# A change to a kernel

A Trainium2 kernel in raw Bass. Each change is traced through the code before it is run; then its result is given, and at the end why.

## The inputs

From the reference program:

~~~python
kernel_name = 'mk_flamingo_gated_d2_seqx_r8_c8ef26'
~~~

The reference program's inputs, by name, type and shape:

~~~text
x: float32 [64, 64, 128]
ctx_2048: float32 [64, 64, 256]
mask_BxS2_if0: int32 [64, 64]
g_xattn: float32 [2]
g_ffn: float32 [2]
L0_xattn_w_qkv: float32 [384, 128]
L0_xattn_w_proj: float32 [128, 128]
L0_xattn_b_proj: float32 [128]
L0_ffn_gate_w: float32 [128, 8]
L0_ffn_sh_gate: float32 [128, 256]
L0_ffn_sh_up: float32 [128, 256]
L0_ffn_sh_down: float32 [256, 128]
L0_ffn_rt_gate: float32 [8, 128, 256]
L0_ffn_rt_up: float32 [8, 128, 256]
L0_ffn_rt_down: float32 [8, 256, 128]
L1_xattn_W_in: float32 [128, 128]
L1_xattn_b_in: float32 [128]
L1_xattn_g_res: float32 [128]
L1_xattn_g_init: float32 [256]
L1_ffn_router_w: float32 [8, 128]
L1_ffn_router_b: float32 [8]
L1_ffn_expert_w: float32 [8, 128, 128]
L1_ffn_expert_b: float32 [8, 128]
~~~

## The kernel

This version passes the check below. Parts that the changes do not touch are left out, as marked.

~~~python
from contextlib import ExitStack
import numpy as np
import concourse.bass as bass
from concourse import mybir
F32 = mybir.dt.float32
F16 = mybir.dt.float16
BF16 = mybir.dt.bfloat16
I32 = mybir.dt.int32
U32 = mybir.dt.uint32
ALU = mybir.AluOpType
ACT = mybir.ActivationFunctionType
AX = mybir.AxisListType
ds = bass.ds
P = 128
CREDIT = 2
TURN = 4
EPS = 1e-5
class Tile:
    def __init__(self, n, turn=None, unroll=TURN):
        self.n, self.turn = n, turn
        self.t = n if turn is None else n + unroll * turn
        self.pair = n // 2 if turn is None else n // 2 + unroll // 2 * turn
        self.quad = n // 4 if turn is None else n // 4 + turn
        self.par, self.slot = n % 2, n % 4
    def cols(self, width):
        return ds(self.t * width, width)
    def done(self, per_tile=1, event=0):
        return (self.t + CREDIT) * per_tile + event + 1
    def freed(self, per_tile=1, event=0, back=None):
        back = CREDIT * per_tile if back is None else back
        return (self.t + CREDIT) * per_tile + event + 1 - back
    def quad_done(self, per_quad=1, event=0):
        return (self.quad + 1) * per_quad + event + 1
    def quad_freed(self, per_quad=1, event=0):
        return self.quad * per_quad + event + 1
def walk(eng, tiles, depth, step, before_loop=None, unroll=TURN):
    first = -(-depth // unroll) * unroll
    assert tiles % unroll == 0 and tiles > first
    def peeled(s):
        step(lambda lag: Tile(s - lag) if 0 <= s - lag < tiles else None)
    for s in range(first):
        peeled(s)
    if before_loop:
        before_loop()
    with eng.Fori(0, (tiles - first) // unroll) as turn:
        for k in range(unroll):
            step(lambda lag: Tile(first + k - lag, turn, unroll))
    for s in range(tiles, tiles + depth):
        peeled(s)
def walk_flat(tiles, depth, step):
    for s in range(tiles + depth):
        step(lambda lag: Tile(s - lag) if 0 <= s - lag < tiles else None)
def flamingo_gated_two_layers(nc, x, ctx_k, ctx_v_swapped, consts, gates, w_qkv, w_proj, b_proj, gate_w,
                              sh_gate_up, sh_down, rt_gate_up, rt_down, patch_mask, w_in, b_in, g_res, g_init,
                              router_w, router_b, expert_w, expert_b, out):
    NT = x.shape[1] // P
    D = P
    H, HD = 16, 8
    HG, G = 4, 4
    SEQ = 64
    E = 8
    FF = 256
    PAIRS = P // SEQ
    NS = (NT * P + E * (P - 1)) // P
    NS += -NS % TURN
    CT = 4
    NC = NT // CT
    LAGS = 6
    REGION = NT * P + P
    SPARE = NS - NT
    DW = D + 1
    AHEAD = 12
    with ExitStack() as ctx:
        def sb(name, shape, dt=F32):
            return ctx.enter_context(nc.sbuf_tensor(name, shape, dt))
        def sem(name):
            return ctx.enter_context(nc.semaphore(name))
        X = sb("X", [P, NT * D])
        CK = sb("CK", [P, NT * D])
        CV = sb("CV", [P, NT * D])
        VALL = sb("VALL", [P, NT * DW])
        CW = [P, P, P, P, E, E, NS, 1, SEQ, TURN * E, HG]
        CO = [sum(CW[:i]) for i in range(len(CW))]
        cst = sb("cst", [P, sum(CW)])
        identf, upper, ones, decay, exp_no, exp_no8, tile_start, patch_no, place_no, regions, in_group = (
            cst[:, o:o + w] for o, w in zip(CO, CW))
        ident16 = sb("ident16", [P, P], F16)
        halfneg = sb("halfneg", [P, 1])
        epsc = sb("epsc", [P, 1])
        gate = sb("gate", [P, 4])
        tgate = sb("tgate", [P, 4])
        wqkv = sb("wqkv", [P, 3 * D])
        wproj = sb("wproj", [P, D])
        bproj = sb("bproj", [P, D])
        st = sb("st", [P, 2, 6])
        mv = sb("mv", [P, 2, 2])
# ... lines 97 to 111 left out
        on = sb("on", [P, 2, D])
        onT = sb("onT", [P, 2, P])
        spare = stack.rearrange("p s w h c -> p (s w h c)").bitcast(F32)
        def twin(k):
            return spare[:, k * 2 * D:(k + 1) * 2 * D].rearrange("p (s d) -> p s d", s=2)
        XN2 = VALL.rearrange("p (t d) -> p t d", d=DW)
        XNT = sb("XNT", [P, NT * P])
        gatew = sb("gatew", [P, 64])
# ... lines 120 to 127 left out
        before = sb("before", [P, TURN, E], BF16)
# ... lines 129 to 133 left out
        places = sb("places", [P, NT], U32)
# ... lines 135 to 153 left out
        YS = sb("YS", [P, 4, D])
# ... lines 155 to 171 left out
        vv, nm, roots, shifts = (sb(n, [P, 2, 2]) for n in ("vv", "nm", "roots", "shifts"))
# ... lines 173 to 187 left out
        DP = CV
# ... lines 189 to 195 left out
        ROWS = E * REGION + SPARE * P
        sorted_x = nc.dram_tensor("sorted_x", (ROWS, DW), F32).ap()
        sorted_y = nc.dram_tensor("sorted_y", (NS * P, D), F32).ap()
        plugs = nc.dram_tensor("plugs", (NT * PAIRS, SEQ), F32).ap()
        PS = ctx.enter_context(nc.psum_tensor("PS", [P, 8, 512], F32))
        def hi_twice(par, w):
            at = stack[:, par, w, :, 0:16 if w == 0 else 32].rearrange("p h (c d) -> p h c d", c=2)
            return at[:, :, :, 0:8]
        def twice_over(src):
            return src.unsqueeze(2).to_broadcast([P, H, 2, HD])
        def bank16(b):
            return PS[:, b, :].bitcast(F16)
        TILE_CHUNKS = [(0, 2), (2, 8), (8, NT)]
# ... lines 209 to 215 left out
        gates_ready = sem("gates_ready")
        names = ("stats moments normed var_eps rstd_ready bias_added hi_ready v_kept lo_ready "
                 "ctx_hi v_half ctx_stacked xnT_done qkv_done xnT_kept qk_turned ctx_turned q_kept q_spread "
                 "k_kept ctx_kept scored maxed max_turned max_kept scored_t exped v_spread averaged "
                 "o_kept o_turned recip_ready o_normed on_turned on_kept projected x_updated")
        S = {n: sem("a_" + n) for n in names.split()}
        shift_placed = [sem("a_shift_placed0"), sem("a_shift_placed1")]
        for n in "stats moments var_eps copied normed kept xnT_done xnT_kept routed".split():
            S["r_" + n] = sem("r_" + n)
        more_in = sem("more_in")
        mask_in = sem("mask_in")
        ends_here = sem("ends_here")
        ends_step = sem("ends_step")
        late_in = sem("late_in")
        late_ready = sem("late_ready")
        shd_ready = sem("shd_ready")
        bias_ready = sem("bias_ready")
        for n in "choice faded summed ranked placed score".split():
            S["k_" + n] = sem("k_" + n)
        rank_consts = sem("rank_consts")
        all_counted = sem("all_counted")
        sort_step = sem("sort_step")
        tails_known = sem("tails_known")
        places_known = sem("places_known")
        rows_known = sem("rows_known")
        texp_ready = sem("texp_ready")
        spare_zero = sem("spare_zero")
        tails_zero = sem("tails_zero")
        scattered = sem("scattered")
        for n in "gated lifted acted down added".split():
            S["h_" + n] = sem("h_" + n)
        xs_in = [sem(f"xs_in{c}") for c in range(4)]
        for n in "turned turned_kept lifted gated acted act_turned act_kept down kept".split():
            S["e_" + n] = sem("e_" + n)
        stored = [sem(f"stored{c}") for c in range(4)]
        y_in = [sem(f"y_in{c}") for c in range(NT // 4)]
        squared = sem("squared")
        sq_summed = sem("sq_summed")
        swap_in = sem("swap_in")
        crms_step = sem("crms_step")
        plug_step = sem("plug_step")
        plug_out = sem("plug_out")
        plug_in = sem("plug_in")
        for n in "hp_ready depooled dp_kept picked placed put".split():
            S["c_" + n] = sem("c_" + n)
        for n in ("x2 stats moments vars roots means shifts hn_ready hnT_done hnT_kept added mixed x3 stats2 moments2 "
                  "normed xnT_done xnT_kept routed choice spread mask_turned mask_kept masked "
                  "summed out_ready").split():
            S["l_" + n] = sem("l_" + n)
        out_done = sem("out_done")
        block = ctx.enter_context(nc.Block())
        def arrived(eng, sems, tile):
            if tile is not None and tile.turn is None:
                for c, (lo, _) in enumerate(TILE_CHUNKS):
                    if tile.n == lo:
                        eng.wait_ge(sems[c], 16)
                        eng.nop(nofuse=True)
        def quad_credit(eng, *entries):
            for name, per_quad in entries:
                eng.sem_inc(S[name], per_quad)
        def credit(eng, *entries):
            for name, per_tile in entries:
                eng.sem_inc(S[name], CREDIT * per_tile)
        @block.sync
        def _(sp):
            sp.dma_start(X[:, 0:2 * D], x[:, 0:2 * D]).then_inc(x_in[0], 16)
            sp.dma_start(cst[:], consts).then_inc(consts_in, 16)
            sp.dma_start(CK[:, 0:2 * D], ctx_k[:, 0:2 * D]).then_inc(ck_in[0], 16)
            sp.dma_start(wqkv[:], w_qkv).then_inc(weights_in, 16)
            sp.dma_start(gate[:], gates).then_inc(consts_in, 16)
# ... lines 286 to 297 left out
            def step(stage):
                a = stage(3)
                if a:
                    sp.wait_ge(S["max_kept"], a.done())
                    for hg in range(HG):
                        sp.dma_start(qbd[32 * hg + 24:32 * hg + 25, a.slot, :, hg, :],
                                     mT[HG * hg:HG * hg + G, a.par, :]).then_inc(shift_placed[a.par], 16)
# ... lines 305 to 313 left out
            def load_and_store(stage):
                l, d = stage(0), stage(7)
                if l:
                    if not (l.turn is None and l.n < 4):
                        sp.wait_ge(S["e_acted"], l.freed(back=4))
                    row = sp.value_load(rows_of[0:1, ds(l.t, 1)], min_val=0, max_val=ROWS - P)
                    sp.dma_start(xs[:, l.slot, :], sorted_x[ds(row, P)]).then_inc(xs_in[l.slot], 16)
                if d:
                    sp.wait_ge(S["e_kept"], d.done())
                    sp.dma_start(sorted_y[ds(d.t * P, P)], YS[:, d.slot, :]).then_inc(stored[d.slot], 16)
            walk(sp, NS, 7, load_and_store)
            def store_out(stage):
                o = stage(12)
                if o:
                    sp.wait_ge(S["l_out_ready"], o.done())
                    sp.dma_start(out[:, o.cols(D)], X[:, o.cols(D)]).then_inc(out_done, 16)
            walk(sp, NT, 12, store_out)
            sp.wait_ge(out_done, 16 * NT)
        @block.gpsimd
        def _(pool):
            credit(pool, ("rstd_ready", 1), ("var_eps", 1), ("bias_added", 1), ("v_spread", 1),
                   ("v_half", 1), ("r_copied", 1), ("r_var_eps", 1),
                   ("r_kept", 1))
            quad_credit(pool, ("k_score", 2), ("k_summed", 4))
            credit(pool, *((n, 1) for n in "l_x2 l_vars l_roots l_means l_shifts l_added".split()))
            pool.memset(halfneg[:], -0.5)
            pool.memset(epsc[:], EPS)
            pool.memset(two_eps[:, 0:1], EPS * EPS / (1 + EPS))
            pool.memset(two_eps[:, 1:2], EPS)
            pool.memset(minus[:], -1.0)
            pool.memset(halves[:], -0.5)
            pool.memset(stack[:], 0.0)
            pool.memset(vp[:], 1.0).then_inc(pool_consts, 1)
            pool.wait_ge(pool_consts, 1)
            pool.memset(stack[:, :, 1:3, :, 24:25], 1.0)
            pool.memset(zeros[:], 0.0).then_inc(pool_consts, 1)
            pool.wait_ge(pool_consts, 2)
            late_loads = ((shd, sh_down), (rdn, rt_down), (w1, expert_w), (winT, w_in), (gres, g_res),
                          (rw1, router_w), (rb1, router_b), (b1, expert_b),
                          *((ginit4[:, q * D:q * D + D], g_init) for q in range(CT)),
                          *((binB4[:, q * D:q * D + D], b_in) for q in range(CT)), (rgu, rt_gate_up))
            def step(stage):
                l, f, a, m, c, b, k, e, o = (stage(i) for i in (0, 1, 4, 7, 9, 12, 13, 14, 16))
                if m:
                    pool.wait_ge(S["r_moments"], m.done())
                    pool.tensor_tensor(ve2[:, m.par:m.par + 1], mv2[:, m.par, 1:2], epsc[:], ALU.add)\
                        .then_inc(S["r_var_eps"], 1)
                    pool.tensor_copy(mvr[:, ds(m.t, 1)], mv2[:, m.par, 0:1])
                    pool.wait_ge(S["r_var_eps"], m.done())
                    pool.tensor_tensor(rstdr[:, ds(m.t, 1)], ve2[:, m.par:m.par + 1], halfneg[:], ALU.pow)\
                        .then_inc(S["r_copied"], 1)
                if a:
# ... lines 366 to 370 left out
                    for half in range(2):
# ... lines 372 to 376 left out
                        pool.tensor_copy(vp[rows, a.par, half, :, 0:HD],
                                         XN2[rows, a.t, 0:D].rearrange("p (h d) -> p h d", h=H))
                        pool.tensor_copy(vp[rows, a.par, 1 - half, :, 0:HD],
                                         CV[rows, a.cols(D)].rearrange("p (h d) -> p h d", h=H))\
                            .then_inc(S["v_spread" if half else "v_half"], 1)
                    pool.wait_ge(S["v_spread"], a.done())
                if l:
                    pool.wait_ge(S["moments"], l.done())
                    pool.tensor_tensor(ve[:, l.par:l.par + 1], mv[:, l.par, 1:2], epsc[:], ALU.add)\
                        .then_inc(S["var_eps"], 1)
# ... lines 387 to 389 left out
                if f:
                    pool.wait_ge(S["normed"], f.done())
                    if f.turn is None and f.n == 0:
                        pool.wait_ge(weights_ready, 3)
                    xt = X[:, f.cols(D)]
                    pool.tensor_tensor(xt, xt, bproj[:], ALU.add).then_inc(S["bias_added"], 1)
                if c:
                    pool.wait_ge(S["r_normed"], c.done())
                    pool.tensor_copy(XN2[:, c.t, 0:D], xr[:, c.par, :]).then_inc(S["r_kept"], 1)
                if k and k.slot == 3:
                    pool.wait_ge(S["k_faded"], k.quad_done())
                    pool.tensor_scalar(den[:], faded[:], 1.0, None, ALU.add).then_inc(S["k_score"], 1)
                    pool.wait_ge(S["k_score"], k.quad_done(2, 0))
                    pool.tensor_tensor(XN2[:, 4 * k.quad:4 * k.quad + 4, D], den[:], minus[:, 0:1].to_broadcast([P, TURN]),
                                       ALU.pow).then_inc(S["k_score"], 1)
                if b and b.slot == 3:
                    if b.quad == 0:
                        pool.wait_ge(rank_consts, 1)
                    pool.wait_ge(S["k_choice"], b.quad_done(5, 4))
# ... lines 409 to 418 left out
                if o:
                    pool.wait_ge(S["k_placed"], o.quad_done(2, 1))
                    pool.wait_ge(S["k_score"], o.quad_done(2, 1))
                    pool.wait_ge(S["r_kept"], o.done())
                    pool.indirect_dma_start(out=sorted_x,
                                            out_offset=bass.IndirectOffsetOnAxis(ap=posu[:, o.t:o.t + 1], axis=0),
                                            in_=XN2[:, o.t, :], in_offset=None).then_inc(scattered, 16)
                if l and 2 <= l.n < 12:
                    for dst, src in late_loads[2 * l.n - 4:2 * l.n - 2]:
# ... lines 428 to 431 left out
            walk_flat(NT, 16, step)
            pool.wait_ge(late_in, 16 * 17)
            for w, k in ((rdn, 2), (ginit4, 1), (binB4, 1), (w1, 3)):
                pool.tensor_scalar(w[:], w[:], tgate[:, k:k + 1], None, ALU.mult).then_inc(late_ready, 1)
            pool.wait_ge(plug_step, 2)
            pool.dma_start(plugs, pm[:, 3, :]).then_inc(plug_out, 16)
            pool.wait_ge(plug_out, 16)
            pool.wait_ge(S["h_down"], Tile(NC - 1).done())
            for q in range(PAIRS):
                rows = slice(SEQ * q, SEQ * q + SEQ)
                pool.dma_start(plug[rows].rearrange("p (t s) -> p t s", t=NT),
                               plugs.rearrange("(t q) s -> q t s", q=PAIRS)[q:q + 1].to_broadcast([SEQ, NT, SEQ]))\
                    .then_inc(plug_in, 16)
            pool.wait_ge(sq_summed, 2 * NC + 2)
            for q in range(PAIRS):
                pool.dma_start(ssv[SEQ * q:SEQ * q + SEQ, 1, :], ssv[SEQ * (1 - q):SEQ * (2 - q), 0, :])\
                    .then_inc(swap_in, 16)
            pool.wait_ge(swap_in, 32)
            pool.tensor_tensor(crms[:], ssk[:], ssv[:, 1, :], ALU.add).then_inc(crms_step, 1)
            pool.wait_ge(crms_step, 1)
            pool.tensor_scalar(crms[:], crms[:], 0.5 / D, EPS, ALU.mult, ALU.add).then_inc(crms_step, 1)
            pool.wait_ge(crms_step, 2)
            pool.tensor_tensor(crms[:], crms[:], halfneg[:].to_broadcast([P, NT]), ALU.pow).then_inc(crms_step, 1)
            def gather(t):
                pool.indirect_dma_start(out=XN2[:, t, 0:D], out_offset=None, in_=sorted_y,
                                        in_offset=bass.IndirectOffsetOnAxis(ap=places[:, t:t + 1], axis=0))\
                    .then_inc(y_in[t // 4], 16)
            pool.wait_ge(places_known, 1)
            for done in stored:
                pool.wait_ge(done, 16 * (NS // 4))
            for t in range(AHEAD):
                gather(t)
            def last_step(stage):
                x, v, f, a = (stage(i) for i in (0, 2, 4, 6))
                if x:
                    if x.t + AHEAD < NT:
                        gather(x.t + AHEAD)
                    if x.slot == 0:
                        pool.wait_ge(y_in[x.quad], 64)
                    pool.tensor_tensor(X[:, x.cols(D)], X[:, x.cols(D)], XN2[:, x.t, 0:D], ALU.add)\
                        .then_inc(S["l_x2"], 1)
                if v or a:
                    turn = v.done() if v else a.done() + 4
                    both = slice(0 if v else 1, 2 if a else 1)
                    par = (v or a).par
                    if v:
                        pool.wait_ge(S["l_moments"], v.done())
                        pool.wait_ge(S["l_hn_ready"], v.freed())
                    if a:
                        pool.wait_ge(S["l_moments2"], a.done())
                        pool.wait_ge(S["l_normed"], a.freed())
                    pool.tensor_tensor(vv[:, par, both], mm[:, par, both, 1], two_eps[:, both], ALU.add)\
                        .then_inc(S["l_vars"], 1)
                    pool.tensor_tensor(nm[:, par, both], mm[:, par, both, 0], minus[:, both], ALU.mult)\
                        .then_inc(S["l_means"], 1)
                    pool.wait_ge(S["l_vars"], turn)
                    pool.tensor_tensor(roots[:, par, both], vv[:, par, both], halves[:, both], ALU.pow)\
                        .then_inc(S["l_roots"], 1)
                    pool.wait_ge(S["l_means"], turn)
                    pool.wait_ge(S["l_roots"], turn)
                    pool.tensor_tensor(shifts[:, par, both], nm[:, par, both], roots[:, par, both], ALU.mult)\
                        .then_inc(S["l_shifts"], 1)
                if f:
                    pool.wait_ge(S["l_hn_ready"], f.done())
                    if f.turn is None and f.n == 0:
                        pool.wait_ge(S["c_put"], Tile(NC - 1).done())
                    pool.tensor_tensor(X[:, f.cols(D)], X[:, f.cols(D)], DP[:, f.cols(D)], ALU.add)\
                        .then_inc(S["l_added"], 1)
            walk_flat(NT, 12, last_step)
        @block.scalar
        def _(act):
            credit(act, ("xnT_kept", 1), ("exped", 4), ("on_kept", 1), ("hi_ready", 1), ("v_kept", 1),
                   ("max_kept", 1), ("o_kept", 1), ("ctx_hi", 1), ("q_kept", 1), ("ctx_kept", 1),
                   ("r_xnT_kept", 1))
# ... lines 506 to 508 left out
            def ctx_hi(f):
                arrived(act, ck_in, f)
                act.wait_ge(S["ctx_turned"], f.freed())
                nc.scalar.copy(hi_twice(f.par, 2), twice_over(CK[:, f.cols(D)].rearrange("p (h d) -> p h d", h=H)))\
                    .then_inc(S["ctx_hi"], 1)
            def exp_chunk(b, j):
                act.wait_ge(S["scored_t"], b.done(4, j))
                act.wait_ge(S["averaged"], b.freed(4, j, back=4))
                nc.scalar.activation(pexp[:, j, :], PS[:, 2 + j % 2, :], ACT.Exp).then_inc(S["exped"], 1)
            def step(stage):
# ... lines 519 to 547 left out
                if f:
# ... lines 549 to 553 left out
                    last.then_inc(S["hi_ready"], 1)
                    nc.scalar.copy(XN2[:, ds(f.t, 1), 0:D], PS[:, 4, 3 * P:4 * P].unsqueeze(1)).then_inc(S["v_kept"], 1)
                if b:
                    exp_chunk(b, 2)
                if c:
                    act.wait_ge(S["r_routed"], c.freed())
                    act.wait_ge(S["r_xnT_done"], c.done())
                    nc.scalar.copy(xrT[:, c.par, :], PS[:, 6, 2 * P:3 * P])
                    nc.scalar.copy(XNT[:, c.cols(P)], PS[:, 6, 2 * P:3 * P]).then_inc(S["r_xnT_kept"], 1)
                if b:
                    exp_chunk(b, 3)
# ... lines 565 to 579 left out
            def shared_step(stage):
                c = stage(0)
                if c:
                    for i in range(2):
                        act.wait_ge(S["h_lifted"], c.done(2, i))
                        act.wait_ge(S["h_acted"], c.freed(2, i, back=2))
                        nc.scalar.activation(sg[:, i, :], PS[:, 2 * i, :], ACT.Silu).then_inc(S["h_gated"], 1)
# ... lines 587 to 608 left out
            walk(act, NS, 7, sorted_step)
            act.wait_ge(S["e_kept"], Tile(NS - 1).done())
            for c in range(NC):
                l = Tile(c)
                if c == 0:
                    act.wait_ge(crms_step, 3)
                    act.wait_ge(S["e_acted"], Tile(NS - 1).done())
                act.wait_ge(S["c_depooled"], l.freed())
                for q in range(CT):
# ... lines 618 to 621 left out
            def last_step(stage):
                l, f, n, b, m = (stage(i) for i in (3, 4, 7, 8, 10))
                if l:
                    act.wait_ge(S["l_hnT_done"], l.freed())
                    act.wait_ge(S["l_shifts"], l.done())
                    nc.scalar.activation(hn[:, l.par, :], X[:, l.cols(D)], ACT.Identity,
                                         bias=shifts[:, l.par, 0:1], scale=roots[:, l.par, 0:1]).then_inc(S["l_hn_ready"], 1)
                if n:
                    act.wait_ge(S["l_xnT_done"], n.freed())
                    act.wait_ge(S["l_shifts"], n.done() + 4)
                    nc.scalar.activation(xn[:, n.par, :], X[:, n.cols(D)], ACT.Identity, bias=shifts[:, n.par, 1:2],
                                         scale=roots[:, n.par, 1:2]).then_inc(S["l_normed"], 1)
                if f:
                    act.wait_ge(S["l_mixed"], f.freed())
                    act.wait_ge(S["l_hnT_done"], f.done())
                    nc.scalar.copy(hnT[:, f.par, :], PS[:, 0, 0:P]).then_inc(S["l_hnT_kept"], 1)
                if b:
                    if not (b.turn is None and b.n < 2):
                        act.wait_ge(S["l_masked"], b.freed(back=4))
                    act.wait_ge(S["l_xnT_done"], b.done())
                    nc.scalar.copy(xnT4[:, b.slot, :], PS[:, 2, 0:P]).then_inc(S["l_xnT_kept"], 1)
                if m:
                    act.wait_ge(S["l_summed"], m.freed())
                    act.wait_ge(S["l_mask_turned"], m.done())
                    nc.scalar.copy(mask1T[:, m.par, :], bank16(0)[0:E, 512:512 + P]).then_inc(S["l_mask_kept"], 1)
            walk(act, NT, 12, last_step)
        @block.vector
        def _(dve):
# ... lines 650 to 675 left out
            def rank_constants():
                dve.tensor_copy(upper16[:], upper)
                dve.tensor_copy(ones16[:], ones)
                dve.memset(before[:, 0, :], 0.0)
                dve.tensor_scalar(edges[:], exp_no, float(REGION), float(REGION), ALU.mult, ALU.add)
                dve.tensor_copy(regions16[:], regions).then_inc(rank_consts, 1)
# ... lines 682 to 696 left out
            def place(k):
                dve.wait_ge(S["k_ranked"], k.quad_done())
                dve.tensor_tensor(mine[:], ranks, onehot[:], ALU.mult).then_inc(S["k_placed"], 1)
                dve.wait_ge(S["k_placed"], k.quad_done(2, 0))
                dve.tensor_reduce(posu[:, ds(k.quad * TURN, TURN)], mine[:], AX.X, ALU.max).then_inc(S["k_placed"], 1)
            def max_chunk(a, j):
                dve.wait_ge(S["scored"], a.done(4, j))
                dve.tensor_reduce(negm[:, a.par, :, j], PS[:, j % 2, :].rearrange("p (h k) -> p h k", h=HG),
                                  AX.X, ALU.max, negate=True).then_inc(S["maxed"], 1)
            def step(stage):
# ... lines 707 to 711 left out
                if l:
                    arrived(dve, x_in, l)
                    dve.bn_stats(st[:, l.par, :], X[:, l.cols(D)]).then_inc(S["stats"], 1)
                if m:
                    dve.wait_ge(S["bias_added"], m.done())
# ... lines 717 to 728 left out
                if m:
                    dve.wait_ge(S["x_updated"], m.done())
                    dve.nop(nofuse=True)
                    dve.bn_stats(str_[:, m.par, :], X[:, m.cols(D)]).then_inc(S["r_stats"], 1)
                if f:
                    dve.wait_ge(S["ctx_hi"], f.done())
# ... lines 735 to 741 left out
                if l:
                    dve.wait_ge(S["stats"], l.done())
                    dve.nop(nofuse=True)
                    dve.bn_aggr(mv[:, l.par, :], st[:, l.par, :]).then_inc(S["moments"], 1)
                if s:
                    dve.wait_ge(S["q_kept"], s.done())
# ... lines 748 to 791 left out
            def then(ins):
                chained[0] += 1
                ins.then_inc(sort_step, 1)
                dve.wait_ge(sort_step, chained[0])
# ... lines 796 to 820 left out
            then(dve.tensor_reduce(back[:], beyond, AX.X, ALU.add))
            dve.tensor_tensor(places[:], posf[:], back[:], ALU.subtract).then_inc(places_known, 1)
            def shared_step(stage):
                c, d = stage(0), stage(1)
# ... lines 825 to 831 left out
                if d:
                    dve.wait_ge(S["h_down"], d.done())
                    xc = X[:, ds(d.t * CT * D, CT * D)]
                    dve.tensor_tensor(xc, PS[:, 4 + d.par, :], xc, ALU.add).then_inc(S["h_added"], 1)
            def all_pairs(part):
                lo, hi = part * SEQ // 2, part * SEQ // 2 + SEQ // 2
                if not part:
                    dve.wait_ge(ends_step, 6)
                dve.tensor_tensor(pcmp[:, lo:hi], ends16[:, 1, lo:hi].unsqueeze(2).to_broadcast([SEQ, SEQ // 2, SEQ]),
                                  ends16[:, 0, :].unsqueeze(1).to_broadcast([SEQ, SEQ // 2, SEQ]), ALU.is_equal)\
                    .then_inc(ends_here, 1)
            def any_of_half(w, seen):
                dve.wait_ge(ends_here, seen)
                into = pcmp[:, :, 0:w] if w > 1 else pm[:, 1, :].unsqueeze(2)
                dve.tensor_tensor(into, pcmp[:, :, 0:w], pcmp[:, :, w:2 * w], ALU.max).then_inc(ends_here, 1)
            def boundaries():
                dve.wait_ge(ends_here, 8)
                dve.tensor_tensor_scan(pm[:, 2, :], onesf[0:SEQ, 0:SEQ], pm[:, 1, :], -1.0, ALU.mult, ALU.add)\
                    .then_inc(plug_step, 1)
                dve.wait_ge(plug_step, 1)
                dve.tensor_scalar(pm[:, 3, :], pm[:, 2, :], 0.0, float(SEQ - 1), ALU.max, ALU.min).then_inc(plug_step, 1)
# ... lines 853 to 872 left out
            def sorted_step(stage):
                l, s, d = stage(0), stage(3), stage(6)
                if d:
                    dve.wait_ge(S["e_down"], d.done())
                    if not (d.turn is None and d.n < 4):
                        dve.wait_ge(stored[d.slot], 16 * d.quad)
                    dve.tensor_copy(YS[:, d.slot, :], PS[:, 6 + d.par, 0:D]).then_inc(S["e_kept"], 1)
                if s:
# ... lines 881 to 892 left out
            def context_step(stage):
# ... lines 894 to 899 left out
                    dve.wait_ge(S["c_placed"], l.freed())
                    for q in range(PAIRS):
                        rows = slice(SEQ * q, SEQ * q + SEQ)
                        last = dve.tensor_scalar(
                            pick[rows, l.par, :].rearrange("p (t s) -> p t s", t=CT)[:, :, SEQ * q:SEQ * q + SEQ],
                            plug[rows, l.n * CT * SEQ:(l.n + 1) * CT * SEQ].rearrange("p (t s) -> p t s", t=CT),
                            patch_no[rows], None, ALU.is_equal)
                    last.then_inc(S["c_picked"], 1)
                if f:
                    if f.n == 0:
                        dve.wait_ge(S["e_act_turned"], Tile(NS - 1).done())
                        dve.wait_ge(late_ready, 4)
                    dve.wait_ge(S["c_placed"], f.freed())
                    dve.wait_ge(S["c_depooled"], f.done())
                    dve.tensor_tensor(dp[:, f.par, :], PS[:, f.par, :], ginit4[:], ALU.mult).then_inc(S["c_dp_kept"], 1)
                if a:
                    dve.wait_ge(S["c_placed"], a.done())
                    dve.tensor_tensor(DP[:, a.n * CT * D:(a.n + 1) * CT * D], PS[:, 2 + a.par, :], binB4[:], ALU.add)\
                        .then_inc(S["c_put"], 1)
            for c in range(NC + 2):
                context_step(lambda lag: Tile(c - lag) if 0 <= c - lag < NC else None)
            def last_step(stage):
                w, a, r, m, o = (stage(i) for i in (1, 6, 9, 10, 12))
                if w:
                    dve.wait_ge(S["l_x2"], w.done())
                    dve.bn_stats(st[:, w.par, :], X[:, w.cols(D)]).then_inc(S["l_stats"], 1)
                if a:
                    dve.wait_ge(S["l_added"], a.done())
                    dve.wait_ge(S["l_mixed"], a.done())
                    dve.tensor_tensor(X[:, a.cols(D)], PS[:, 1, 0:D], X[:, a.cols(D)], ALU.add).then_inc(S["l_x3"], 1)
                if w:
                    dve.wait_ge(S["l_shifts"], w.freed())
                    dve.wait_ge(S["l_stats"], w.done())
                    dve.nop(nofuse=True)
                    dve.bn_aggr(mm[:, w.par, 0, :], st[:, w.par, :]).then_inc(S["l_moments"], 1)
                if r:
                    dve.wait_ge(S["l_routed"], r.done())
                    dve.tensor_tensor(lg1[:, r.par, :], PS[:, 3, 0:E], rb1[:], ALU.add).then_inc(S["l_choice"], 1)
                if a:
                    dve.wait_ge(S["l_x3"], a.done())
                    dve.nop(nofuse=True)
                    dve.bn_stats(str_[:, a.par, :], X[:, a.cols(D)]).then_inc(S["l_stats2"], 1)
                if r:
                    dve.wait_ge(S["l_choice"], r.done(6, 0))
                    dve.nop(nofuse=True)
                    dve.max(mx8[:, r.par, :], lg1[:, r.par, :]).then_inc(S["l_choice"], 1)
                if a:
                    dve.wait_ge(S["l_shifts"], a.freed() + 4)
                    dve.wait_ge(S["l_stats2"], a.done())
                    dve.nop(nofuse=True)
                    dve.bn_aggr(mm[:, a.par, 1, :], str_[:, a.par, :]).then_inc(S["l_moments2"], 1)
                if r:
                    dve.wait_ge(S["l_choice"], r.done(6, 1))
                    dve.nop(nofuse=True)
                    dve.max_index(ix8[:, r.par, :], mx8[:, r.par, :], lg1[:, r.par, :]).then_inc(S["l_choice"], 1)
                if m:
                    dve.wait_ge(S["l_spread"], m.done())
                    dve.wait_ge(S["l_summed"], m.freed())
                    dve.tensor_tensor(z[:, m.par], PS[:, 4:6, :].rearrange("p b (e t) -> p (b e) t", t=P),
                                      xnT4[:, m.slot, :].unsqueeze(1).to_broadcast([P, E, P]), ALU.mult)\
                        .then_inc(S["l_masked"], 1)
                if r:
                    dve.wait_ge(S["l_choice"], r.done(6, 2))
                    dve.tensor_copy(ixf[:, r.par, :], ix8[:, r.par, 0:2]).then_inc(S["l_choice"], 1)
                if o:
                    dve.wait_ge(S["l_summed"], o.done())
                    dve.tensor_tensor(X[:, o.cols(D)], PS[:, 6 + o.par, 0:D], X[:, o.cols(D)], ALU.add)\
                        .then_inc(S["l_out_ready"], 1)
                if r:
                    dve.wait_ge(S["l_mask_turned"], r.freed())
                    dve.wait_ge(S["l_spread"], r.freed())
                    dve.wait_ge(S["l_choice"], r.done(6, 3))
                    dve.tensor_scalar(mask1[:, r.par, 0, :], exp_no, ixf[:, r.par, 0:1], None, ALU.is_equal)\
                        .then_inc(S["l_choice"], 1)
                    dve.wait_ge(S["l_choice"], r.done(6, 4))
                    dve.scalar_tensor_tensor(out=mask1[:, r.par, 1, :], in0=exp_no, scalar=ixf[:, r.par, 1:2],
                                             in1=mask1[:, r.par, 0, :], op0=ALU.is_equal, op1=ALU.add)\
                        .then_inc(S["l_choice"], 1)
            walk(dve, NT, 12, last_step)
        @block.tensor
        def _(pe):
# ... lines 981 to 986 left out
            def scores_for_max(a, j):
                if j == 0:
                    pe.wait_ge(S["q_spread"], a.done())
                    pe.wait_ge(S["k_kept"], a.done())
                    pe.wait_ge(S["ctx_kept"], a.done())
                pe.wait_ge(S["maxed"], a.freed(4, j, back=2))
                for hg in range(HG):
                    for b in range(2):
                        last = nc.tensor.matmul(PS[64 * b:64 * b + 64, j % 2, hg * P:hg * P + P],
                                                qbd[:, a.slot, j, hg, 64 * b:64 * b + 64], kt[:, a.slot, b, j, :],
                                                start=True, stop=True)
                last.then_inc(S["scored"], 1)
            def scores_by_key(b, j):
                if j == 0:
                    pe.wait_ge(shift_placed[b.par], 64 * (b.pair + 1))
                pe.wait_ge(S["exped"], b.freed(4, j, back=2))
                seq = j // 2
                for g2 in range(2):
                    g = 2 * (j % 2) + g2
                    last = nc.tensor.matmul(PS[:, 2 + j % 2, 256 * g2:256 * g2 + 256], kt[:, b.slot, seq, g, :],
                                            qbd[:, b.slot, g, :, SEQ * seq:SEQ * seq + SEQ], start=True, stop=True)
                last.then_inc(S["scored_t"], 1)
# ... lines 1009 to 1022 left out
            def ranks(tiles):
                return PS[:, 6, 3 * P + TURN * E:3 * P + (TURN + tiles) * E]
            def turn_stack(s, w, bank, col, done):
                for g in range(G):
                    last = nc.tensor.transpose(
                        bank16(bank)[:, col + g * P:col + (g + 1) * P],
                        stack[:, s.par, w, g * HG:g * HG + HG, :].rearrange("p h c -> p (h c)"), ident16[:])
                if done:
                    last.then_inc(S[done], 1)
# ... lines 1032 to 1119 left out
            credit(pe, *((n, 1) for n in ("h_down e_turned e_act_turned e_lifted e_down c_depooled c_placed l_hnT_done "
                                          "l_mixed l_xnT_done l_routed l_spread l_mask_turned l_summed").split()),
                   ("h_lifted", 2))
            pe.wait_ge(S["x_updated"], Tile(NT - 1).done())
            pe.wait_ge(S["k_summed"], Tile(NT - 1).quad_done(4, 3))
            pe.wait_ge(S["k_placed"], Tile(NT - 1).quad_done(2, 0))
            nc.tensor.matmul(ranks(1), ones16[:], regions16[:, 0:E], start=True, stop=False)
            nc.tensor.matmul(ranks(1), ones16[:], before[:, 0, :], start=False, stop=True).then_inc(all_counted, 1)
            pe.wait_ge(more_in, 16)
            def shared_step(stage):
                c, d = stage(0), stage(1)
                if c:
                    if c.turn is None and c.n == 0:
                        pe.wait_ge(S["r_xnT_kept"], Tile(NT - 1).done())
                    for i in range(2):
                        pe.wait_ge(S["h_acted"], c.freed(2, i, back=2))
# ... lines 1136 to 1139 left out
                if d:
                    if d.turn is None and d.n == 0:
                        pe.wait_ge(shd_ready, 1)
                    pe.wait_ge(S["h_acted"], d.done(2, 1))
                    pe.wait_ge(S["h_added"], d.freed())
                    for q in range(CT):
                        for i in range(2):
# ... lines 1147 to 1155 left out
            expert_of = [pe.alloc_register(f"expert_of_slot{k}") for k in range(4)]
            pe.wait_ge(S["h_added"], Tile(NC - 1).done())
            def sorted_step(stage):
                f, s, a, b = (stage(i) for i in range(2, 6))
# ... lines 1160 to 1165 left out
                if f:
                    pe.wait_ge(S["e_turned_kept"], f.freed())
                    pe.wait_ge(xs_in[f.slot], 16 * (f.quad + 1))
                    nc.tensor.transpose(PS[:, f.par, 0:P], xs[:, f.slot, 0:D], identf).then_inc(S["e_turned"], 1)
                if b:
# ... lines 1171 to 1190 left out
            walk(pe, NS, 7, sorted_step)
            pe.wait_ge(S["e_kept"], Tile(NS - 1).done())
            def context_step(stage):
                f, s = stage(0), stage(1)
# ... lines 1195 to 1208 left out
            for c in range(NC + 1):
                context_step(lambda lag: Tile(c - lag) if 0 <= c - lag < NC else None)
            pe.wait_ge(S["c_put"], Tile(NC - 1).done())
            pe.wait_ge(bias_ready, 3)
            def last_step(stage):
                f, s, b, r, m, y = (stage(i) for i in (4, 5, 8, 9, 10, 11))
                if r:
                    pe.wait_ge(S["l_choice"], r.freed(6, 0, back=6))
                    pe.wait_ge(S["l_xnT_kept"], r.done())
                    nc.tensor.matmul(PS[:, 3, 0:64], xnT4[:, r.slot, :], rw1[:], start=True, stop=True)\
                        .then_inc(S["l_routed"], 1)
                if m:
                    pe.wait_ge(S["l_masked"], m.freed(back=1))
                    pe.wait_ge(S["l_choice"], m.done(6, 5))
                    for e in range(E):
                        last = nc.tensor.matmul(PS[:, 4 + e // 4, e % 4 * P:e % 4 * P + P],
                                                mask1[:, m.par, 1, e:e + 1].to_broadcast([P, P]), ident16[:],
                                                start=True, stop=True)
                    last.then_inc(S["l_spread"], 1)
                if f:
                    pe.wait_ge(S["l_hnT_kept"], f.freed(back=1))
                    if m:
                        pe.wait_ge(S["l_mask_kept"], m.freed(back=1))
                    pe.wait_ge(S["l_hn_ready"], f.done())
                    nc.tensor.transpose(PS[:, 0, 0:P], hn[:, f.par, :], identf).then_inc(S["l_hnT_done"], 1)
                if s:
                    pe.wait_ge(S["l_x3"], s.freed(back=1))
                    pe.wait_ge(S["l_hnT_kept"], s.done())
                    nc.tensor.matmul(PS[:, 1, 0:D], hnT[:, s.par, :], winT[:], start=True, stop=True)\
                        .then_inc(S["l_mixed"], 1)
                if b:
                    pe.wait_ge(S["l_xnT_kept"], b.freed(back=1))
                    pe.wait_ge(S["l_normed"], b.done())
                    nc.tensor.transpose(PS[:, 2, 0:P], xn[:, b.par, :], identf).then_inc(S["l_xnT_done"], 1)
                if y:
                    pe.wait_ge(S["l_out_ready"], y.freed())
                    pe.wait_ge(S["l_masked"], y.done())
                    for e in range(E):
                        nc.tensor.matmul(PS[:, 6 + y.par, 0:D], z[:, y.par, e, :], w1[:, e * D:e * D + D],
                                         start=(e == 0), stop=False)
                if m:
                    pe.wait_ge(*((S["l_hnT_kept"], f.done()) if f else (S["l_mask_kept"], m.freed(back=1))))
                    nc.tensor.transpose(bank16(0)[0:E, 512:512 + P], mask1[:, m.par, 1, :], ident16[:])\
                        .then_inc(S["l_mask_turned"], 1)
                if y:
                    pe.wait_ge(S["l_mask_kept"], y.done())
                    nc.tensor.matmul(PS[:, 6 + y.par, 0:D], mask1T[:, y.par, :], b1[:], start=False, stop=True)\
                        .then_inc(S["l_summed"], 1)
            walk(pe, NT, 12, last_step)
def constants(ns):
# ... lines 1259 to 1266 left out
    region[0] = np.tile(np.arange(8) * 33 * P, 4)
# ... lines 1268 to 1270 left out
def kernel(**inputs):
# ... lines 1272 to 1277 left out
    def pad64(a):
        return _np.pad(a, ((0, 0), (0, 64 - a.shape[1])))
    def by_tile(a):
        return a.reshape(nt, 128, -1).transpose(1, 0, 2).reshape(128, -1)
# ... lines 1282 to 1308 left out
    args = [nc.dram_tensor(k, v.shape, _mybir.dt.from_np(v.dtype), kind="ExternalInput").ap() for k, v in arrays.items()]
    args.append(nc.dram_tensor("out_dram", (128, nt * 128), _mybir.dt.float32, kind="ExternalOutput").ap())
# ... lines 1311 to 1314 left out
~~~

## The check

Each version is built for the chip and then run in the instruction-level simulator with its race detector on. The run must end, and the outputs must be finite and agree with the reference within bounds. A version can fail by a data race, a semaphore race, a deadlock, NaN or inf, wrong values, a read of memory that it has not written, or a refusal by the build. The simulator fills memory that was never written with NaN and refuses most reads of bytes that still belong to an earlier tile. The race detector takes semaphore waits and drains, with what follows from them, as order. Queue order serves between TensorE's matmuls and transposes, except in the row-tile case below; on another engine it does not order a compute instruction's write after an earlier compute instruction's read, whatever the distance. It also counts as data races, when nothing orders them, two engines on one PSUM bank and 32-partition quadrant, reads included; two matmuls from different row tiles of one tiling mode into one bank and quadrant; and two Pool instructions in which different Q7 cores both read or both write the same 16 partitions, the cores being counted from each operand's start partition. A wait on an engine's compute instruction covers its earlier compute instructions. Most reads of SBUF or PSUM bytes last written under another tensor's name are refused, padding included.

## Change 1, to the kernel above

~~~diff
--- before.py
+++ after.py
@@ -69,7 +69,7 @@
     REGION = NT * P + P
     SPARE = NS - NT
     DW = D + 1
-    AHEAD = 12
+    AHEAD = 4
     with ExitStack() as ctx:
         def sb(name, shape, dt=F32):
             return ctx.enter_context(nc.sbuf_tensor(name, shape, dt))
@@ -248,7 +248,7 @@
         for n in "turned turned_kept lifted gated acted act_turned act_kept down kept".split():
             S["e_" + n] = sem("e_" + n)
         stored = [sem(f"stored{c}") for c in range(4)]
-        y_in = [sem(f"y_in{c}") for c in range(NT // 4)]
+        y_in = [sem(f"y_in{c}") for c in range(4)]
         squared = sem("squared")
         sq_summed = sem("sq_summed")
         swap_in = sem("swap_in")
@@ -258,7 +258,7 @@
         plug_in = sem("plug_in")
         for n in "hp_ready depooled dp_kept picked placed put".split():
             S["c_" + n] = sem("c_" + n)
-        for n in ("x2 stats moments vars roots means shifts hn_ready hnT_done hnT_kept added mixed x3 stats2 moments2 "
+        for n in ("stats moments vars roots means shifts hn_ready hnT_done hnT_kept added mixed x3 stats2 moments2 "
                   "normed xnT_done xnT_kept routed choice spread mask_turned mask_kept masked "
                   "summed out_ready").split():
             S["l_" + n] = sem("l_" + n)
@@ -335,7 +335,7 @@
                    ("v_half", 1), ("r_copied", 1), ("r_var_eps", 1),
                    ("r_kept", 1))
             quad_credit(pool, ("k_score", 2), ("k_summed", 4))
-            credit(pool, *((n, 1) for n in "l_x2 l_vars l_roots l_means l_shifts l_added".split()))
+            credit(pool, *((n, 1) for n in "l_vars l_roots l_means l_shifts l_added".split()))
             pool.memset(halfneg[:], -0.5)
             pool.memset(epsc[:], EPS)
             pool.memset(two_eps[:, 0:1], EPS * EPS / (1 + EPS))
@@ -453,10 +453,13 @@
             pool.wait_ge(crms_step, 2)
             pool.tensor_tensor(crms[:], crms[:], halfneg[:].to_broadcast([P, NT]), ALU.pow).then_inc(crms_step, 1)
             def gather(t):
-                pool.indirect_dma_start(out=XN2[:, t, 0:D], out_offset=None, in_=sorted_y,
-                                        in_offset=bass.IndirectOffsetOnAxis(ap=places[:, t:t + 1], axis=0))\
-                    .then_inc(y_in[t // 4], 16)
+                if t >= 4:
+                    pool.wait_ge(y_in[t % 4], 16 * (t // 4))
+                pool.indirect_dma_start(out=X[:, t * D:t * D + D], out_offset=None, in_=sorted_y,
+                                        in_offset=bass.IndirectOffsetOnAxis(ap=places[:, t:t + 1], axis=0),
+                                        compute_op=ALU.add).then_inc(y_in[t % 4], 16)
             pool.wait_ge(places_known, 1)
+            pool.wait_ge(S["h_added"], Tile(NC - 1).done())
             for done in stored:
                 pool.wait_ge(done, 16 * (NS // 4))
             for t in range(AHEAD):
@@ -466,10 +469,6 @@
                 if x:
                     if x.t + AHEAD < NT:
                         gather(x.t + AHEAD)
-                    if x.slot == 0:
-                        pool.wait_ge(y_in[x.quad], 64)
-                    pool.tensor_tensor(X[:, x.cols(D)], X[:, x.cols(D)], XN2[:, x.t, 0:D], ALU.add)\
-                        .then_inc(S["l_x2"], 1)
                 if v or a:
                     turn = v.done() if v else a.done() + 4
                     both = slice(0 if v else 1, 2 if a else 1)
@@ -921,7 +920,7 @@
             def last_step(stage):
                 w, a, r, m, o = (stage(i) for i in (1, 6, 9, 10, 12))
                 if w:
-                    dve.wait_ge(S["l_x2"], w.done())
+                    dve.wait_ge(y_in[w.slot], 16 * (w.quad + 1))
                     dve.bn_stats(st[:, w.par, :], X[:, w.cols(D)]).then_inc(S["l_stats"], 1)
                 if a:
                     dve.wait_ge(S["l_added"], a.done())
~~~

### Trace

1. The hunks in order.
 - `AHEAD = 12` becomes 4, the number of gathers issued before `last_step`.
 - `y_in` becomes four semaphores, indexed by `t % 4` instead of `t // 4`.
 - `x2` leaves the `l_` names, and `l_x2` leaves the Pool credit list.
 - `gather(t)` writes `X[:, t*D:t*D+D]` with `compute_op=ALU.add` instead of overwriting `XN2[:, t, 0:D]`. It first waits on `y_in[t % 4]` when `t >= 4`.
 - Pool gains a wait on `h_added` before the gathers.
 - Pool's per-tile add of XN2 into X, with its `y_in` wait and `l_x2` increment, goes.
 - DVE's `bn_stats` waits `y_in[w.slot] >= 16 * (w.quad + 1)` instead of `l_x2`.

2. Sizes. `region[0] = ... * 33 * P` with `REGION = NT * P + P` gives NT = 32, so NC = 8. X tile t occupies bytes 512t to 512t+511 of each partition. No buffer grows and four semaphores replace eight, so space needs no sum.

3. Does any printed line still use `S["l_x2"]`? The `last_step` of Pool, ACT, DVE and PE is printed whole. Its only increment, wait and credit were the three edited places. No KeyError shows.

4. Are the `y_in` counts unambiguous? Gathers 0 to 3 start at value 0 and each raises its own semaphore to 16. At s=0, `gather(4)` waits `y_in[0] >= 16`, so gather 0 has landed before gather 4 can add. At s=10, gather 14 waits `y_in[2] >= 48`, the total after 2, 6 and 10. At s=27, gather 31 waits `y_in[3] >= 112`, after seven gathers. The Trainium skill's DMA page warns that two DMAs in flight on one semaphore can fill each other's count. Here at most one per semaphore is in flight, so a multiple of 16 has one meaning.

5. DVE's side. In `walk(dve, NT, 12, ...)`, first is 12 and w has lag 1. Tile 0 waits `y_in[0] >= 16`. In the Fori, w.n is 11, 12, 13, 14: slots 3, 0, 1, 2 and quads 2+turn, then 3+turn. At turn 2, k=1 the tile is t = 20, slot 0, quad 5, threshold 96: gathers 0, 4, 8, 12, 16 and 20. The final tile 31 is peeled: slot 3, quad 7, threshold 128, which equals eight gathers. All are reached, and none can pass early.

6. Can Pool and DVE block each other? Pool at step s issues gather s+4, then waits `l_moments` of tile s-2. That needs gather s-2, issued at step s-6 or in the prologue. For s=2, tile 0 needs gather 0, sent before the loop. `gather(s+4)` itself waits only for gather s, which is already on the queue and depends on nothing later. No cycle forms.

7. Does the accumulate meet another access to X before it? The last earlier writer is DVE's shared step, `dve.tensor_tensor(xc, PS[:, 4 + d.par, :], xc, ALU.add).then_inc(S["h_added"], 1)`. Pool now waits `h_added >= 10` for Tile(7). The credit of two that this presumes is in left-out lines, yet PE waits the same expression before `sorted_step`. That wait covers DVE's earlier reads of X too. Those bytes were written as X from the first load on, so the read half finds initialised data under the right name.

8. Does it meet a later access? DVE reads tile w only after its `y_in`. ACT's `hn` read waits `l_shifts`, which follows `l_moments`, which follows that `bn_stats`. Pool's DP add waits `l_hn_ready`; DVE's `l_x3` write waits `l_added`; the store waits `l_out_ready`. Gathers in flight cover other 512-byte column ranges, so no read-modify-write overlaps another writer, the hazard the DMA page describes. Each destination row is named once; only the source is indexed by `places`, so duplicate destinations do not arise.

9. Is the source ready? `places_known` and the loop `pool.wait_ge(done, 16 * (NS // 4))` on all four `stored` precede the first gather, unchanged. The arithmetic is X plus the same sorted_y row as before, in fp32, added once.

10. What did `l_x2` order in passing? It came from Pool at step w and covered Pool's waits up to step w-1; `y_in` for tile w stems from step w-4. Suspicion: DVE's `bn_stats` rewrites `st[:, w.par, :]`, read by `bn_aggr` of w-2, and queue order does not serve on DVE. In the preceding step DVE itself waited `S["l_stats"]` for w-1, an increment from `bn_stats(w-1)`, issued after `bn_aggr(w-2)`. A wait on an engine's compute instruction covers its earlier compute instructions, so this closes.

11. Other DVE writes. `mm[:, w.par, 0, :]` waits `l_shifts` w.freed(), which follows the Pool reads of tile w-2 through `l_vars` and `l_means`. `mm[:, a.par, 1, :]` waits `a.freed() + 4`; Pool's turn numbers match, as v = s-2 and a = s-6. `str_` closes through the self-wait on `l_stats2` of a-1. X at a and o have their own waits. `vv`, `nm` and `roots` on Pool are guarded by `l_hn_ready` and `l_normed` freed counts, untouched by the edit.

12. Legality. The DMA page ties per-element accumulation to the GpSimd queue, which issues this one. X and sorted_y are both F32, so no cast is involved, and rows are 512 contiguous bytes. The page speaks of accumulating DMAs direct or indirect; for an indirect gather with add into SBUF in particular the Trainium skill does not say more, so some uncertainty rests there.

13. Weighing: no fault followed from the traced counts or orderings. The riskiest new access is the accumulating gather into X; before it `pool.wait_ge(S["h_added"], Tile(NC - 1).done())` closes it, and after it DVE's `y_in` wait. The version is expected to pass, with a small remainder for the builder's or simulator's treatment of this gather and for the left-out lines.

Verdict before the run: it passes the check (chance of passing: 84 in 100).

### Result

The version passed the check. It also gave the right result on a Trainium2 chip.

## Why change 1 passed

A near version failed with a semaphore race:

~~~text
SemaphoreRace: DVE (I-5249) waits for semaphore $208 y_in0 >= 16, which can be met by Pool (I-1711) (incremented it to 16) and also by Pool (I-1747) (incremented it to 64): on hardware the wait may pass after either.
~~~

From that version to this one:

~~~diff
--- before.py
+++ after.py
@@ -70,5 +70,5 @@
     SPARE = NS - NT
     DW = D + 1
-    AHEAD = 12
+    AHEAD = 4
     with ExitStack() as ctx:
         def sb(name, shape, dt=F32):
@@ -454,4 +454,6 @@
             pool.tensor_tensor(crms[:], crms[:], halfneg[:].to_broadcast([P, NT]), ALU.pow).then_inc(crms_step, 1)
             def gather(t):
+                if t >= 4:
+                    pool.wait_ge(y_in[t % 4], 16 * (t // 4))
                 pool.indirect_dma_start(out=X[:, t * D:t * D + D], out_offset=None, in_=sorted_y,
                                         in_offset=bass.IndirectOffsetOnAxis(ap=places[:, t:t + 1], axis=0),
~~~

The riskiest place is the reuse of four semaphores by 32 accumulating gathers. DVE waits `y_in[w.slot], 16 * (w.quad + 1)`, so a value of 16 must mean that gather 0 landed.

`pool.wait_ge(y_in[t % 4], 16 * (t // 4))` keeps that true. Gather 4 waits for 16, gather 14 for 48, gather 31 for 112, so each semaphore has at most one gather in flight.

The near version lacks that wait and has `AHEAD = 12`. Gathers 0, 4 and 8 are then in flight on `y_in[0]` together, and gather 12 follows at the first `last_step`. The message says that `y_in0 >= 16` can be met by I-1711 (to 16) and also by I-1747 (to 64). These are likely gathers 0 and 12, since 64 is the fourth increment.

`AHEAD = 4` alone would still issue gather 4 unordered (not run).

The rule comes from the message. The Trainium skill's DMA page gives the hazard: two DMAs in flight on one semaphore can fill each other's count. The kernel before the change also shared a semaphore among four gathers, but waited for 64, the total of all four.

The add into X is safe after `pool.wait_ge(S["h_added"], Tile(NC - 1).done())`.

The trace in hindsight. Step 4 decided it: one gather in flight per semaphore, with thresholds 16, 48 and 112 that recount correctly. Step 5's thresholds 96 and 128 also match six and eight gathers.



Step 7 relied on a credit of two for `h_added` in left-out lines. The pass and the right chip result settle the doubt in step 12 about an indirect gather that adds into SBUF, for this use.

To carry over. When DMAs that used separate semaphores, or one full-total wait, come to share a semaphore with intermediate thresholds, check for each wait that every DMA it does not count is issued only after the ones it counts on that semaphore have fully landed, or after that wait. Here a lookahead of 4 alone does not give that order.
